# A change to a kernel

A Trainium2 kernel in Tile. Each change is traced through the code before it is run; then its result is given, and at the end why.

## The inputs

The reference program's inputs, by name, type and shape:

~~~text
x: float32 [2708, 256]
adj: float32 [2708, 2708]
L0_gnn_W: float32 [256, 256]
L0_gnn_B: float32 [256]
L0_ffn_Wg: float32 [256, 8]
L0_ffn_bg: float32 [8]
L0_ffn_W1: float32 [8, 256, 1024]
L0_ffn_b1: float32 [8, 1024]
L0_ffn_W2: float32 [8, 1024, 256]
L0_ffn_b2: float32 [8, 256]
L1_gnn_W: float32 [256, 256]
L1_gnn_b: float32 [256]
L1_ffn_W1: float32 [256, 1024]
L1_ffn_b1: float32 [1024]
L1_ffn_Wg: float32 [1024, 8]
L1_ffn_bg: float32 [8]
L1_ffn_Wd: float32 [8, 1024, 256]
L1_ffn_bd: float32 [8, 256]
L2_gnn_W: float32 [256, 256]
L2_gnn_attn_src: float32 [1, 256]
L2_gnn_attn_dst: float32 [1, 256]
L2_ffn_Wr: float32 [256, 8]
L2_ffn_br: float32 [8]
L2_ffn_W1: float32 [8, 256, 512]
L2_ffn_b1: float32 [8, 512]
L2_ffn_W2: float32 [8, 512, 256]
L2_ffn_b2: float32 [8, 256]
L2_ffn_gamma: float32 [256]
L2_ffn_beta: float32 [256]
L3_gnn_W: float32 [256, 256]
L3_gnn_a_l: float32 [4, 64]
L3_gnn_a_r: float32 [4, 64]
L3_ffn_weight: float32 [256, 256]
L3_ffn_bias: float32 [256]
~~~

## The kernel

This version passes the check below.

~~~python
from contextlib import ExitStack
import concourse.bass as bass
import concourse.tile as tile
from concourse import mybir
from concourse.masks import make_identity
from concourse._compat import with_exitstack
F32 = mybir.dt.float32
BF16 = mybir.dt.bfloat16
U8 = mybir.dt.uint8
AF = mybir.ActivationFunctionType
ALU = mybir.AluOpType
AX = mybir.AxisListType
P = 128
N = 2708
D = 256
DC = D // P
E = 8
NT = (N + P - 1) // P
W = 512
CHUNKS = [(c, min(W, N - c)) for c in range(0, N, W)]
EPS = 1e-5
BIG = 1e30
def rows(t):
    return min(P, N - t * P)
def tiles_of(c0, w):
    return [(t, t * P - c0, rows(t)) for t in range(c0 // P, (c0 + w + P - 1) // P)]
@with_exitstack
def adj_ffn4(ctx: ExitStack, tc: tile.TileContext, a: dict, out: bass.AP):
    nc = tc.nc
    v, s, g, te = nc.vector, nc.scalar, nc.gpsimd, nc.tensor
    const = ctx.enter_context(tc.tile_pool(name="const", bufs=1))
    work = ctx.enter_context(tc.tile_pool(name="work", bufs=3))
    small = ctx.enter_context(tc.tile_pool(name="small", bufs=3))
    psum = ctx.enter_context(tc.tile_pool(name="psum", bufs=3, space=bass.MemoryType.PSUM))
    def ps_tmp():
        return psum.tile([P, W], F32, tag="tmp", name="ps_tmp")
    def ps_acc():
        return psum.tile([P, W], F32, tag="acc", name="ps_acc", bufs=5)
    ident = const.tile([P, P], F32, name="ident")
    make_identity(nc, ident)
    neg1 = const.tile([P, 1], F32, name="neg1")
    v.memset(neg1, -1.0)
    ones = const.tile([P, 1], F32, name="ones")
    v.memset(ones, 1.0)
    ones_bf = const.tile([P, 1], BF16, name="ones_bf")
    v.memset(ones_bf, 1.0)
    rev = const.tile([P, 1, E], F32, name="rev")
    g.iota(rev[:, 0, :], pattern=[[-1, E]], base=E, channel_multiplier=0,
           allow_small_or_imprecise_dtypes=True)
    x = const.tile([P, NT, D], F32, name="x")
    for t in range(NT):
        nc.sync.dma_start(x[: rows(t), t, :], a["x"][t * P : t * P + rows(t), :])
    def row_bc(pool, name, n):
        ap = a[name]
        t = pool.tile([P, n], F32, name=name)
        g.dma_start(t, bass.AP(tensor=ap.tensor, offset=ap.offset, ap=[[0, P], [1, n]]))
        return t
    def mat(pool, name, n):
        t = pool.tile([P, DC, n], F32, name=name)
        g.dma_start(t, a[name].rearrange("(c p) n -> p c n", p=P))
        return t
    def ln_stats(src):
        mv = small.tile([P, NT, 2], F32, name="mv", bufs=2)
        v.memset(mv[:, NT - 1, :], 0.0)
        for t in range(NT):
            r = rows(t)
            st = small.tile([P, 6], F32, name="st")
            v.bn_stats(st[:r], src[:r, t, :])
            v.bn_aggr(mv[:r, t, :], st[:r])
        rstd = small.tile([P, NT], F32, name="rstd", bufs=2)
        v.tensor_scalar(rstd, mv[:, :, 1], EPS, None, op0=ALU.add)
        s.activation(rstd, rstd, AF.Sqrt)
        v.reciprocal(rstd, rstd)
        return mv, rstd
    def norm(dst, src, t, st):
        mv, rstd = st
        r = rows(t)
        v.tensor_scalar(dst, src[:r, t, :], mv[:r, t, 0:1], rstd[:r, t : t + 1],
                        op0=ALU.subtract, op1=ALU.mult)
    def layernorm_T(xnT, keep=None):
        st = ln_stats(x)
        for t in range(NT):
            r = rows(t)
            xn = keep[:r, t, :] if keep is not None else work.tile([P, D], F32, name="xn")[:r]
            norm(xn, x, t, st)
            p = ps_tmp()
            for c in range(DC):
                te.transpose(p[:, c * P : c * P + r], xn[:, c * P : (c + 1) * P], ident[:r, :r])
            s.copy(xnT[:, :, t * P : t * P + r],
                   p[:, : DC * P].rearrange("p (c t) -> p c t", c=DC)[:, :, :r])
    def project(xnT, w_sb, n, emit):
        for t in range(NT):
            r = rows(t)
            p = ps_tmp()
            for c in range(DC):
                te.matmul(p[:r, :n], lhsT=xnT[:, c, t * P : t * P + r], rhs=w_sb[:, c, :],
                          start=(c == 0), stop=(c == DC - 1))
            emit(t, r, p[:r, :n])
    def first_max(gt, vals, nt):
        mx = gt.tile([P, nt, 1], F32, name="g_mx", tag=f"g_mx{nt}")
        v.tensor_reduce(mx, vals, AX.X, ALU.max)
        c = gt.tile([P, nt, E], F32, name="g_c", tag=f"g_c{nt}")
        v.tensor_tensor(c, vals, mx.to_broadcast([P, nt, E]), ALU.is_ge)
        v.tensor_tensor(c, c, rev.to_broadcast([P, nt, E]), ALU.mult)
        cm = gt.tile([P, nt, 1], F32, name="g_cm", tag=f"g_cm{nt}")
        v.tensor_reduce(cm, c, AX.X, ALU.max)
        oh = gt.tile([P, nt, E], F32, name="g_oh", tag=f"g_oh{nt}")
        v.tensor_tensor(oh, c, cm.to_broadcast([P, nt, E]), ALU.is_equal)
        return oh, mx
    def softmax8(gt, vals, nt):
        mx = gt.tile([P, nt, 1], F32, name="s_mx", tag=f"s_mx{nt}")
        v.tensor_reduce(mx, vals, AX.X, ALU.max)
        e = gt.tile([P, nt, E], F32, name="s_e", tag=f"s_e{nt}")
        v.tensor_tensor(e, vals, mx.to_broadcast([P, nt, E]), ALU.subtract)
        s.activation(e, e, AF.Exp)
        sm = gt.tile([P, nt, 1], F32, name="s_sm", tag=f"s_sm{nt}")
        v.tensor_reduce(sm, e, AX.X, ALU.add)
        v.reciprocal(sm, sm)
        v.tensor_tensor(e, e, sm.to_broadcast([P, nt, E]), ALU.mult)
        return e
    def top2_weights(gt, w, vals, nt):
        oh1, v1 = first_max(gt, vals, nt)
        rest = gt.tile([P, nt, E], F32, name="g_rest", tag=f"g_rest{nt}")
        v.scalar_tensor_tensor(rest, oh1, -BIG, vals, op0=ALU.mult, op1=ALU.add)
        oh2, v2 = first_max(gt, rest, nt)
        e2 = gt.tile([P, nt, 1], F32, name="g_e2", tag=f"g_e2{nt}")
        v.tensor_tensor(e2, v2, v1, ALU.subtract)
        s.activation(e2, e2, AF.Exp)
        w1 = gt.tile([P, nt, 1], F32, name="g_w1", tag=f"g_w1{nt}")
        v.tensor_scalar(w1, e2, 1.0, None, op0=ALU.add)
        v.reciprocal(w1, w1)
        v.tensor_tensor(e2, e2, w1, ALU.mult)
        v.tensor_tensor(oh1, oh1, w1.to_broadcast([P, nt, E]), ALU.mult)
        v.tensor_tensor(oh2, oh2, e2.to_broadcast([P, nt, E]), ALU.mult)
        v.tensor_tensor(w, oh1, oh2, ALU.add)
    def load_expert(wp, l, e, H):
        w1 = wp.tile([P, DC, H], F32, tag="w1", name="w1")
        nc.sync.dma_start(w1, a[f"L{l}_ffn_W1"][e].rearrange("(c p) h -> p c h", p=P))
        w2 = wp.tile([P, H // P, D], F32, tag="w2", name="w2")
        nc.sync.dma_start(w2, a[f"L{l}_ffn_W2"][e].rearrange("(c p) d -> p c d", p=P))
        return w1, w2
    def hidden(hT, xnT, w1, b1, c0, w, HC):
        for f in range(HC):
            p = ps_tmp()
            for c in range(DC):
                te.matmul(p[:, :w], lhsT=w1[:, c, f * P : (f + 1) * P], rhs=xnT[:, c, c0 : c0 + w],
                          start=(c == 0), stop=(c == DC - 1))
            s.activation(hT[:, f, :w], p[:, :w], AF.Gelu, bias=b1(f))
    def experts(l, H, loaded, wp, hp, xnT, b1, b2, wd, nw, acc):
        HC = H // P
        for t in range(NT):
            r = rows(t)
            if t < nw:
                p = ps_tmp()
                te.transpose(p[:E, :r if nw > 1 else P], wd[: r if nw > 1 else P, t, :],
                             ident[: r if nw > 1 else P, : r if nw > 1 else P])
                wT = hp.tile([E, P], F32, name="wT")
                v.tensor_copy(wT[:, : r if nw > 1 else P], p[:E, : r if nw > 1 else P])
                q = ps_tmp()
                te.matmul(q[: r if nw > 1 else P, :D], lhsT=wT[:, : r if nw > 1 else P], rhs=b2,
                          start=True, stop=True)
                bias = q
                if nw == 1:
                    bias = hp.tile([P, D], F32, name="b2w", bufs=1)
                    v.tensor_copy(bias, q[:, :D])
            v.tensor_tensor(acc[:r, t, :], acc[:r, t, :], bias[:r, :D], ALU.add)
        for e in range(E):
            w1, w2 = loaded.pop(0)
            if e + len(loaded) + 1 < E:
                loaded.append(load_expert(wp, l, e + len(loaded) + 1, H))
            for c0, w in CHUNKS:
                hT = hp.tile([P, HC, W], F32, tag="hT", name="hT")
                hidden(hT, xnT, w1, lambda f: b1[:, e, f : f + 1], c0, w, HC)
                for t, k, r in tiles_of(c0, w):
                    p = ps_acc()
                    for f in range(HC):
                        te.matmul(p[:r, :D], lhsT=hT[:, f, k : k + r], rhs=w2[:, f, :],
                                  start=(f == 0), stop=(f == HC - 1))
                    v.scalar_tensor_tensor(acc[:r, t, :], p[:r, :D],
                                           wd[:r, t if nw > 1 else 0, e : e + 1], acc[:r, t, :],
                                           op0=ALU.mult, op1=ALU.add)
    def load_adj(pool, j, c0, w):
        t = pool.tile([P, W], F32, tag="adj", name="adj", bufs=6)
        nc.sync.dma_start(t[: rows(j), :w], a["adjT"][j * P : j * P + rows(j), c0 : c0 + w])
        return t
    deg = const.tile([P, NT], F32, name="deg")
    v.memset(deg, 0.0)
    with tc.tile_pool(name="w0", bufs=2) as wp, tc.tile_pool(name="t0", bufs=1) as tp:
        w_sb = mat(tp, "L0_gnn_W", D)
        b_bc = row_bc(tp, "L0_gnn_B", D)
        wg = mat(tp, "L0_ffn_Wg", E)
        bg = row_bc(tp, "L0_ffn_bg", E)
        b1 = tp.tile([P, E, 1024 // P], F32, name="b1")
        g.dma_start(b1, a["L0_ffn_b1"])
        b2 = tp.tile([E, D], F32, name="b2")
        g.dma_start(b2, a["L0_ffn_b2"])
        xnT = tp.tile([P, DC, N], F32, name="xnT")
        with tc.tile_pool(name="g0", bufs=3) as gp:
            msg = gp.tile([P, NT, D], F32, name="msg", bufs=1)
            layernorm_T(xnT)
            project(xnT, w_sb, D,
                    lambda t, r, p: v.tensor_tensor(msg[:r, t, :], p, b_bc[:r], ALU.add))
            loaded = None
            for c0, w in CHUNKS:
                own = tiles_of(c0, w)
                acc = [ps_acc() for _ in own]
                cs = gp.tile([P, W], F32, name="cs", bufs=2)
                g.memset(cs, 0.0)
                for j in range(NT):
                    r = rows(j)
                    ad = load_adj(gp, j, c0, w)[:r, :w]
                    g.tensor_tensor(cs[:r, :w], cs[:r, :w], ad, ALU.add)
                    rr = gp.tile([P, W], F32, name="rr")[:r, :w]
                    g.tensor_scalar(rr, ad, 0.0, None, op0=ALU.is_equal)
                    g.tensor_tensor(rr, rr, ad, ALU.add)
                    wt = gp.tile([P, W], F32, name="wt")[:r, :w]
                    v.reciprocal(wt, rr)
                    s.activation(wt, wt, AF.Square, bias=neg1[:r])
                    s.activation(wt, wt, AF.Exp, scale=-2.0)
                    v.scalar_tensor_tensor(wt, rr, 1.0, wt, op0=ALU.is_lt, op1=ALU.mult)
                    for (t, k, q), p in zip(own, acc):
                        te.matmul(p[:q, :D], lhsT=wt[:, k : k + q], rhs=msg[:r, j, :],
                                  start=(j == 0), stop=(j == NT - 1))
                if loaded is None:
                    loaded = [load_expert(wp, 0, e, 1024) for e in range(2)]
                for (t, k, q), p in zip(own, acc):
                    v.tensor_tensor(x[:q, t, :], x[:q, t, :], p[:q, :D], ALU.add)
                    d = ps_tmp()
                    te.matmul(d[:q, :1], lhsT=cs[:, k : k + q], rhs=ones, start=True, stop=True)
                    v.tensor_copy(deg[:q, t : t + 1], d[:q, :1])
        with tc.tile_pool(name="h0", bufs=2) as hp:
            layernorm_T(xnT)
            lg = hp.tile([P, NT, E], F32, name="lg", bufs=1)
            v.memset(lg[:, NT - 1, :], 0.0)
            project(xnT, wg, E, lambda t, r, p: v.tensor_tensor(lg[:r, t, :], p, bg[:r], ALU.add))
            wd = hp.tile([P, NT, E], F32, name="wd", bufs=1)
            top2_weights(hp, wd, lg, NT)
            experts(0, 1024, loaded, wp, hp, xnT, b1, b2, wd, NT, x)
    with tc.tile_pool(name="t1", bufs=1) as tp:
        w_sb = mat(tp, "L1_gnn_W", D)
        b_bc = row_bc(tp, "L1_gnn_b", D)
        w1 = mat(tp, "L1_ffn_W1", 1024)
        b1 = tp.tile([P, 1024 // P], F32, name="b1")
        g.dma_start(b1, a["L1_ffn_b1"])
        wg = tp.tile([P, 1024 // P, E], F32, name="wg")
        g.dma_start(wg, a["L1_ffn_Wg"].rearrange("(c p) e -> p c e", p=P))
        bg = row_bc(tp, "L1_ffn_bg", E)
        bd = tp.tile([E, D], F32, name="bd")
        g.dma_start(bd, a["L1_ffn_bd"])
        xnT = tp.tile([P, DC, N], F32, name="xnT")
        wdn = tp.tile([P, 1024 // P, E, D], F32, name="wdn")
        v.tensor_scalar(deg, deg, 1.0, None, op0=ALU.add)
        s.activation(deg, deg, AF.Sqrt)
        v.reciprocal(deg, deg)
        with tc.tile_pool(name="g1", bufs=3) as gp:
            sup = gp.tile([P, NT, D], F32, name="sup", bufs=1)
            layernorm_T(xnT)
            project(xnT, w_sb, D,
                    lambda t, r, p: v.tensor_scalar(sup[:r, t, :], p, deg[:r, t : t + 1], None,
                                                    op0=ALU.mult))
            for c0, w in CHUNKS:
                own = tiles_of(c0, w)
                acc = [ps_acc() for _ in own]
                for j in range(NT):
                    r = rows(j)
                    ad = load_adj(gp, j, c0, w)
                    for t, k, q in own:
                        if t == j:
                            v.tensor_tensor(ad[:r, k : k + r], ad[:r, k : k + r], ident[:r, :r],
                                            ALU.add)
                    for (t, k, q), p in zip(own, acc):
                        te.matmul(p[:q, :D], lhsT=ad[:r, k : k + q], rhs=sup[:r, j, :],
                                  start=(j == 0), stop=(j == NT - 1))
                for (t, k, q), p in zip(own, acc):
                    o = work.tile([P, D], F32, name="o")[:q]
                    v.scalar_tensor_tensor(o, p[:q, :D], deg[:q, t : t + 1], b_bc[:q],
                                           op0=ALU.mult, op1=ALU.add)
                    v.scalar_tensor_tensor(x[:q, t, :], o, 0.0, x[:q, t, :],
                                           op0=ALU.max, op1=ALU.add)
                if c0 < E // 2 * W:
                    for e in (c0 // W * 2, c0 // W * 2 + 1):
                        nc.sync.dma_start(wdn[:, :, e, :],
                                          a["L1_ffn_Wd"][e].rearrange("(c p) d -> p c d", p=P))
        with tc.tile_pool(name="h1", bufs=2) as hp:
            HC = 1024 // P
            layernorm_T(xnT)
            for c0, w in CHUNKS:
                own = tiles_of(c0, w)
                hT = hp.tile([P, HC, W], F32, name="hT")
                hidden(hT, xnT, w1, lambda f: b1[:, f : f + 1], c0, w, HC)
                nt = len(own)
                lg = hp.tile([P, nt, E], F32, name="lg", tag=f"lg{nt}")
                if own[-1][2] < P:
                    v.memset(lg, 0.0)
                for t, k, q in own:
                    p = ps_tmp()
                    for f in range(HC):
                        te.matmul(p[:q, :E], lhsT=hT[:, f, k : k + q], rhs=wg[:, f, :],
                                  start=(f == 0), stop=(f == HC - 1))
                    v.tensor_tensor(lg[:q, t - own[0][0], :], p[:q, :E], bg[:q], ALU.add)
                probs = softmax8(hp, lg, nt)
                sel, _ = first_max(hp, probs, nt)
                v.tensor_tensor(sel, sel, probs, ALU.mult)
                for t, k, q in own:
                    n = t - own[0][0]
                    p = ps_tmp()
                    te.transpose(p[:E, :q], sel[:q, n, :], ident[:q, :q])
                    wT = hp.tile([E, P], F32, name="wT")
                    v.tensor_copy(wT[:, :q], p[:E, :q])
                    p = ps_tmp()
                    te.matmul(p[:q, :D], lhsT=wT[:, :q], rhs=bd, start=True, stop=True)
                    v.tensor_tensor(x[:q, t, :], x[:q, t, :], p[:q, :D], ALU.add)
                    for e in range(0, E, 2):
                        p = ps_acc()
                        for f in range(HC):
                            te.matmul(p[:q, : 2 * D], lhsT=hT[:, f, k : k + q],
                                      rhs=wdn[:, f, e : e + 2, :].rearrange("p e d -> p (e d)"),
                                      start=(f == 0), stop=(f == HC - 1))
                        for i in range(2):
                            v.scalar_tensor_tensor(x[:q, t, :], p[:q, i * D : (i + 1) * D],
                                                   sel[:q, n, e + i : e + i + 1], x[:q, t, :],
                                                   op0=ALU.mult, op1=ALU.add)
    mp = ctx.enter_context(tc.tile_pool(name="mask", bufs=1))
    mask = mp.tile([P, NT, N], U8, name="mask")
    diag = mp.tile([P, NT, P], U8, name="diag")
    def elu_add(o, t, q):
        e = work.tile([P, D], F32, name="elu_e")[:q]
        v.tensor_scalar(e, o, 0.0, None, op0=ALU.min)
        s.activation(e, e, AF.Exp)
        v.scalar_tensor_tensor(x[:q, t, :], o, 0.0, x[:q, t, :], op0=ALU.max, op1=ALU.add)
        v.scalar_tensor_tensor(x[:q, t, :], e, -1.0, x[:q, t, :], op0=ALU.add, op1=ALU.add)
    def attention(cp, src, dst, nh, build_mask, gather, finish):
        mx = cp.tile([P, NT, nh], F32, name="mx")
        v.memset(mx, 0.0)
        full = cp.tile([P, NT], F32, name="full")
        v.memset(full, 0.0)
        with tc.tile_pool(name="amax", bufs=2) as ap:
            acc = ap.tile([P, nh, N], F32, name="amx", bufs=1)
            if build_mask:
                least = ap.tile([P, N], BF16, name="least", bufs=1)
            for j in range(NT):
                r = rows(j)
                if build_mask:
                    ad = ap.tile([P, N], F32, name="adrow")
                    nc.sync.dma_start(ad[:r], a["adjT"][j * P : j * P + r, :])
                    v.tensor_scalar(mask[:r, j, :], ad[:r], 0.0, None, op0=ALU.is_gt)
                    dg = work.tile([P, P], F32, name="dg")
                    v.tensor_tensor(dg[:r, :r], ad[:r, j * P : j * P + r], ident[:r, :r], ALU.add)
                    v.tensor_scalar(diag[:r, j, :r], dg[:r, :r], 0.0, None, op0=ALU.is_gt)
                neg = ap.tile([P, N], BF16, name="negrow")
                v.tensor_scalar(neg[:r], mask[:r, j, :], 1.0, BIG, op0=ALU.subtract, op1=ALU.mult)
                for h in range(nh):
                    sc = src[:r, j, h : h + 1]
                    if j == 0:
                        v.tensor_scalar(acc[:r, h, :], neg[:r], sc, None, op0=ALU.add)
                    else:
                        v.scalar_tensor_tensor(acc[:r, h, :], neg[:r], sc, acc[:r, h, :],
                                               op0=ALU.add, op1=ALU.max)
                if build_mask:
                    if j == 0:
                        v.tensor_copy(least, neg)
                    else:
                        v.tensor_tensor(least[:r], least[:r], neg[:r], ALU.min)
            for t in range(NT):
                r = rows(t)
                p = ps_tmp()
                for h in range(nh):
                    te.transpose(p[:r, h * P : (h + 1) * P], acc[:, h, t * P : t * P + r], ident)
                v.tensor_reduce(mx[:r, t, :],
                                p[:r, : nh * P].rearrange("p (h j) -> p h j", h=nh), AX.X, ALU.max)
                if build_mask:
                    p = ps_tmp()
                    te.matmul(p[:r, :1], lhsT=least[:, t * P : t * P + r], rhs=ones_bf,
                              start=True, stop=True)
                    v.tensor_copy(full[:r, t : t + 1], p[:r, :1])
        flat = lambda z: z.rearrange("p t h -> p (t h)")
        v.tensor_tensor(mx, mx, dst, ALU.add)
        v.scalar_tensor_tensor(flat(mx), flat(mx), 0.2, flat(mx), op0=ALU.mult, op1=ALU.max)
        if build_mask:
            v.tensor_scalar(full, full, 0.0, -BIG, op0=ALU.is_ge, op1=ALU.mult)
            v.tensor_tensor(flat(mx), flat(mx), full, ALU.max)
        A = cp.tile([P, NT, nh], F32, name="A")
        v.tensor_tensor(A, dst, mx, ALU.subtract)
        B = cp.tile([P, NT, nh], F32, name="B")
        v.scalar_tensor_tensor(flat(B), flat(dst), 0.2, flat(mx), op0=ALU.mult, op1=ALU.subtract)
        src5 = cp.tile([P, NT, nh], F32, name="src5")
        v.tensor_scalar(src5, src, 0.2, None, op0=ALU.mult)
        with tc.tile_pool(name="aexp", bufs=2) as ap:
            for c0, w in CHUNKS:
                own = tiles_of(c0, w)
                bc = []
                for col, nm in ((A, "Abc"), (B, "Bbc")):
                    b = ap.tile([P, nh, W], F32, name=nm, bufs=2 if nh == 1 else 1)
                    for h in range(nh):
                        p = ps_tmp()
                        for t, k, q in own:
                            te.transpose(p[:, k : k + q], col[:q, t, h : h + 1].to_broadcast([q, P]),
                                         ident[:q, :q])
                        s.copy(b[:, h, :w], p[:, :w])
                    bc.append(b)
                state = None
                for j in range(NT):
                    r = rows(j)
                    neg = ap.tile([P, W], F32, name="neg")
                    v.tensor_scalar(neg[:r, :w], mask[:r, j, c0 : c0 + w], 1.0, BIG,
                                    op0=ALU.subtract, op1=ALU.mult)
                    e = ap.tile([P, nh, W], F32, name="e", bufs=3)
                    for h in range(nh):
                        u = ap.tile([P, W], F32, name="u", bufs=3)
                        s.activation(u[:r, :w], bc[1][:r, h, :w], AF.Identity,
                                     bias=src5[:r, j, h : h + 1])
                        v.scalar_tensor_tensor(e[:r, h, :w], bc[0][:r, h, :w], src[:r, j, h : h + 1],
                                               u[:r, :w], op0=ALU.add, op1=ALU.max)
                    v.tensor_tensor(e[:r, :, :w], e[:r, :, :w],
                                    neg[:r, None, :w].to_broadcast([r, nh, w]), ALU.add)
                    s.activation(e[:r, :, :w], e[:r, :, :w], AF.Exp)
                    state = gather(state, own, w, j, r, e)
                finish(state, own, w, ap)
    with tc.tile_pool(name="w2", bufs=2) as wp, tc.tile_pool(name="t2", bufs=1) as tp:
        w_sb = mat(tp, "L2_gnn_WT", D)
        as_bc = row_bc(tp, "L2_gnn_attn_src", D)
        ad_bc = row_bc(tp, "L2_gnn_attn_dst", D)
        wr = mat(tp, "L2_ffn_Wr", E)
        br = row_bc(tp, "L2_ffn_br", E)
        b1 = tp.tile([P, E, 512 // P], F32, name="b1")
        g.dma_start(b1, a["L2_ffn_b1"])
        b2 = tp.tile([E, D], F32, name="b2")
        g.dma_start(b2, a["L2_ffn_b2"])
        gam = row_bc(tp, "L2_ffn_gamma", D)
        bet = row_bc(tp, "L2_ffn_beta", D)
        loaded = [load_expert(wp, 2, e, 512) for e in range(2)]
        with tc.tile_pool(name="g2", bufs=1) as gp:
            hh = gp.tile([P, NT, D + 1], F32, name="hh")
            v.memset(hh[:, :, D : D + 1], 1.0)
            src = gp.tile([P, NT, 1], F32, name="src")
            dst = gp.tile([P, NT, 1], F32, name="dst")
            v.memset(src, 0.0)
            v.memset(dst, 0.0)
            with tc.tile_pool(name="x2", bufs=1) as xp:
                xnT = xp.tile([P, DC, N], F32, name="xnT")
                layernorm_T(xnT)
                def take(t, r, p):
                    s.copy(hh[:r, t, :D], p)
                    for vec, col in ((as_bc, src), (ad_bc, dst)):
                        o = work.tile([P, D], F32, name="o")
                        v.scalar_tensor_tensor(o[:r], p, 1.0, vec[:r], op0=ALU.mult, op1=ALU.mult,
                                               accum_out=col[:r, t, :])
                project(xnT, w_sb, D, take)
            def gather2(acc, own, w, j, r, e):
                acc = acc or [ps_acc() for _ in own]
                for (t, k, q), p in zip(own, acc):
                    te.matmul(p[:q, : D + 1], lhsT=e[:r, 0, k : k + q], rhs=hh[:r, j, :],
                              start=(j == 0), stop=(j == NT - 1))
                return acc
            def finish2(acc, own, w, ap):
                for (t, k, q), p in zip(own, acc):
                    rs = small.tile([P, 1], F32, name="rs")
                    v.tensor_scalar(rs[:q], p[:q, D : D + 1], 1e-8, None, op0=ALU.add)
                    v.reciprocal(rs[:q], rs[:q])
                    o = work.tile([P, D], F32, name="o")[:q]
                    v.tensor_scalar(o, p[:q, :D], rs[:q], None, op0=ALU.mult)
                    elu_add(o, t, q)
            attention(gp, src, dst, 1, True, gather2, finish2)
        with tc.tile_pool(name="h2", bufs=2) as hp:
            xnT = hp.tile([P, DC, N], F32, name="xnT", bufs=1)
            y = hp.tile([P, NT, D], F32, name="y", bufs=1)
            layernorm_T(xnT, keep=y)
            xb = hp.tile([P, DC], F32, name="xb", bufs=1)
            v.tensor_reduce(xb, xnT, AX.X, ALU.add)
            v.tensor_scalar(xb, xb, 1.0 / N, None, op0=ALU.mult)
            p = ps_tmp()
            for c in range(DC):
                te.matmul(p[:, :E], lhsT=xb[:, c : c + 1].to_broadcast([P, P]), rhs=wr[:, c, :],
                          start=(c == 0), stop=(c == DC - 1))
            lg = hp.tile([P, 1, E], F32, name="lg", bufs=1)
            v.tensor_tensor(lg[:, 0, :], p[:, :E], br, ALU.add)
            rw = softmax8(hp, lg, 1)
            cap = float(-(-N * 5 // (4 * E)))
            sc = hp.tile([P, 1, E], F32, name="sc", bufs=1)
            v.tensor_scalar(sc, rw, float(N), 1e-30, op0=ALU.mult, op1=ALU.max)
            v.reciprocal(sc, sc)
            v.tensor_scalar(sc, sc, cap, 1.0, op0=ALU.mult, op1=ALU.min)
            v.tensor_tensor(rw, rw, sc, ALU.mult)
            rw = softmax8(hp, rw, 1)
            wd = hp.tile([P, 1, E], F32, name="wd", bufs=1)
            top2_weights(hp, wd, rw, 1)
            experts(2, 512, loaded, wp, hp, xnT, b1, b2, wd, 1, y)
            st = ln_stats(y)
            for t in range(NT):
                q = rows(t)
                o = work.tile([P, D], F32, name="o")[:q]
                norm(o, y, t, st)
                v.tensor_tensor(o, o, gam[:q], ALU.mult)
                v.tensor_tensor(o, o, bet[:q], ALU.add)
                v.tensor_tensor(x[:q, t, :], x[:q, t, :], o, ALU.add)
    NH, DK = 4, D // 4
    with tc.tile_pool(name="t3", bufs=1) as tp:
        w_sb = mat(tp, "L3_gnn_WT", D)
        al = row_bc(tp, "L3_gnn_a_l", D)
        ar = row_bc(tp, "L3_gnn_a_r", D)
        wf = mat(tp, "L3_ffn_weightT", D)
        bf = row_bc(tp, "L3_ffn_bias", D)
        with tc.tile_pool(name="g3", bufs=1) as gp:
            wh = gp.tile([P, NT, NH, DK + 1], F32, name="wh")
            v.memset(wh[:, :, :, DK : DK + 1], 1.0)
            src = gp.tile([P, NT, NH], F32, name="src")
            dst = gp.tile([P, NT, NH], F32, name="dst")
            v.memset(src, 0.0)
            v.memset(dst, 0.0)
            with tc.tile_pool(name="x3", bufs=1) as xp:
                xnT = xp.tile([P, DC, N], F32, name="xnT")
                layernorm_T(xnT)
                def take3(t, r, p):
                    s.copy(wh[:r, t, :, :DK], p.rearrange("p (h d) -> p h d", h=NH))
                    for vec, col in ((ar, src), (al, dst)):
                        o = work.tile([P, D], F32, name="o")
                        v.tensor_tensor(o[:r], p, vec[:r], ALU.mult)
                        v.tensor_reduce(col[:r, t, :], o[:r].rearrange("p (h d) -> p h d", h=NH),
                                        AX.X, ALU.add)
                project(xnT, w_sb, D, take3)
            for j in range(NT):
                r = rows(j)
                v.tensor_copy(mask[:r, j, j * P : j * P + r], diag[:r, j, :r])
            def gather3(acc, own, w, j, r, e):
                acc = acc or [ps_acc() for _ in range(NH)]
                for h, p in enumerate(acc):
                    te.matmul(p[: DK + 1, :w], lhsT=wh[:r, j, h, :], rhs=e[:r, h, :w],
                              start=(j == 0), stop=(j == NT - 1))
                return acc
            def finish3(acc, own, w, ap):
                oT = ap.tile([DK + 1, NH, W], F32, name="oT", bufs=1)
                for h, p in enumerate(acc):
                    s.copy(oT[:, h, :w], p[: DK + 1, :w])
                for t, k, q in own:
                    p = ps_tmp()
                    for h in range(NH):
                        te.transpose(p[:q, h * (DK + 1) : (h + 1) * (DK + 1)], oT[:, h, k : k + q],
                                     ident[: DK + 1, : DK + 1])
                    pv = p[:q, : NH * (DK + 1)].rearrange("p (h d) -> p h d", h=NH)
                    rs = small.tile([P, NH, 1], F32, name="rs4")
                    v.reciprocal(rs[:q], pv[:, :, DK : DK + 1])
                    o = work.tile([P, D], F32, name="o")[:q]
                    v.tensor_tensor(o.rearrange("p (h d) -> p h d", h=NH), pv[:, :, :DK],
                                    rs[:q].to_broadcast([q, NH, DK]), ALU.mult)
                    elu_add(o, t, q)
            attention(gp, src, dst, NH, False, gather3, finish3)
        xnT = tp.tile([P, DC, N], F32, name="xnT")
        layernorm_T(xnT)
        def last(t, r, p):
            o = work.tile([P, D], F32, name="o")
            v.tensor_tensor(o[:r], p, bf[:r], ALU.add)
            v.tensor_tensor(o[:r], o[:r], x[:r, t, :], ALU.add)
            nc.sync.dma_start(out[t * P : t * P + r, :], o[:r])
        project(xnT, wf, D, last)
_AS_THEY_ARE = [
    "x", "L0_gnn_W", "L0_gnn_B", "L0_ffn_Wg", "L0_ffn_bg", "L0_ffn_W1", "L0_ffn_W2", "L0_ffn_b2",
    "L1_gnn_W", "L1_gnn_b", "L1_ffn_W1", "L1_ffn_Wg", "L1_ffn_bg", "L1_ffn_Wd", "L1_ffn_bd",
    "L2_gnn_attn_src", "L2_gnn_attn_dst", "L2_ffn_Wr", "L2_ffn_br", "L2_ffn_W1", "L2_ffn_W2",
    "L2_ffn_b2", "L2_ffn_gamma", "L2_ffn_beta", "L3_gnn_a_l", "L3_gnn_a_r", "L3_ffn_bias",
]
def kernel(**inputs):
    import numpy as np
    import concourse.bacc as bacc
    from concourse.bass_utils import run_bass_kernel_spmd
    given = {name: np.asarray(z) for name, z in inputs.items()}
    laid = {name: given[name] for name in _AS_THEY_ARE}
    laid["adjT"] = given["adj"].T
    laid["L2_gnn_WT"] = given["L2_gnn_W"].T
    laid["L3_gnn_WT"] = given["L3_gnn_W"].T
    laid["L3_ffn_weightT"] = given["L3_ffn_weight"].T
    for name in ("L0_ffn_b1", "L2_ffn_b1"):
        laid[name] = given[name].reshape(E, -1, P).transpose(2, 0, 1)
    laid["L1_ffn_b1"] = given["L1_ffn_b1"].reshape(-1, P).T
    nc = bacc.Bacc("TRN2", target_bir_lowering=False, num_devices=1)
    arrays, aps = {}, {}
    for name, z in laid.items():
        z = np.ascontiguousarray(z)
        arrays[f"in_{name}"] = z
        aps[name] = nc.dram_tensor(f"in_{name}", z.shape, mybir.dt.from_np(z.dtype),
                                   kind="ExternalInput").ap()
    out = nc.dram_tensor("out_0", (N, D), F32, kind="ExternalOutput").ap()
    with tile.TileContext(nc) as tc:
        adj_ffn4(tc, aps, out)
    r = run_bass_kernel_spmd(nc, [arrays], core_ids=[0])
    return r.results[0]["out_0"]
~~~

## The check

Each version is built for the chip and then run in the instruction-level simulator with its race detector on. The run must end, and the outputs must be finite and agree with the reference within bounds. A version can fail by a data race, a semaphore race, a deadlock, NaN or inf, wrong values, a read of memory that it has not written, or a refusal by the build. The simulator fills memory that was never written with NaN and refuses most reads of bytes that still belong to an earlier tile. Tile gives a tile its slot at its first write; tiles of one tag take their slots in the order in which the code first writes them, while other ready work may be reordered; a deadlock over slots is found when the kernel is built.

## Change 1, to the kernel above

~~~diff
--- before.py
+++ after.py
@@ -17,6 +17,7 @@
 E = 8
 NT = (N + P - 1) // P
 W = 512
+HALF = NT // 2
 CHUNKS = [(c, min(W, N - c)) for c in range(0, N, W)]
 EPS = 1e-5
 BIG = 1e30
@@ -31,15 +32,21 @@
     const = ctx.enter_context(tc.tile_pool(name="const", bufs=1))
     work = ctx.enter_context(tc.tile_pool(name="work", bufs=3))
     small = ctx.enter_context(tc.tile_pool(name="small", bufs=3))
-    psum = ctx.enter_context(tc.tile_pool(name="psum", bufs=3, space=bass.MemoryType.PSUM))
+    pools = {}
+    def psum_pool(stack, tmp, acc):
+        pools["psum"] = stack.enter_context(
+            tc.tile_pool(name="psum", bufs=1, space=bass.MemoryType.PSUM))
+        pools["tmp"], pools["acc"] = tmp, acc
     def ps_tmp():
-        return psum.tile([P, W], F32, tag="tmp", name="ps_tmp")
+        return pools["psum"].tile([P, W], F32, tag="tmp", name="ps_tmp", bufs=pools["tmp"])
     def ps_acc():
-        return psum.tile([P, W], F32, tag="acc", name="ps_acc", bufs=5)
+        return pools["psum"].tile([P, W], F32, tag="acc", name="ps_acc", bufs=pools["acc"])
     ident = const.tile([P, P], F32, name="ident")
     make_identity(nc, ident)
-    neg1 = const.tile([P, 1], F32, name="neg1")
-    v.memset(neg1, -1.0)
+    neg2 = const.tile([P, 1], F32, name="neg2")
+    v.memset(neg2, -2.0)
+    tiny = const.tile([P, 1], F32, name="tiny")
+    v.memset(tiny, 1e-12)
     ones = const.tile([P, 1], F32, name="ones")
     v.memset(ones, 1.0)
     ones_bf = const.tile([P, 1], BF16, name="ones_bf")
@@ -195,39 +202,47 @@
         b2 = tp.tile([E, D], F32, name="b2")
         g.dma_start(b2, a["L0_ffn_b2"])
         xnT = tp.tile([P, DC, N], F32, name="xnT")
-        with tc.tile_pool(name="g0", bufs=3) as gp:
+        with tc.tile_pool(name="g0", bufs=3) as gp, ExitStack() as sums:
             msg = gp.tile([P, NT, D], F32, name="msg", bufs=1)
-            layernorm_T(xnT)
-            project(xnT, w_sb, D,
-                    lambda t, r, p: v.tensor_tensor(msg[:r, t, :], p, b_bc[:r], ALU.add))
+            with ExitStack() as first:
+                psum_pool(first, 3, 0)
+                layernorm_T(xnT)
+                project(xnT, w_sb, D,
+                        lambda t, r, p: v.tensor_tensor(msg[:r, t, :], p, b_bc[:r], ALU.add))
+            gsum = sums.enter_context(
+                tc.tile_pool(name="gsum", bufs=1, space=bass.MemoryType.PSUM))
             loaded = None
-            for c0, w in CHUNKS:
-                own = tiles_of(c0, w)
-                acc = [ps_acc() for _ in own]
-                cs = gp.tile([P, W], F32, name="cs", bufs=2)
+            for t0 in range(0, NT, HALF):
+                own = [(t, (t - t0) * P, rows(t)) for t in range(t0, t0 + HALF)]
+                c0, w = t0 * P, own[-1][1] + own[-1][2]
+                acc = [gsum.tile([P, 2, D], F32, name="acc2", bufs=HALF // 2 + 1)
+                       for _ in range(HALF // 2 + 1)]
+                cs = gp.tile([P, HALF * P], F32, name="cs", bufs=1)
                 g.memset(cs, 0.0)
                 for j in range(NT):
                     r = rows(j)
-                    ad = load_adj(gp, j, c0, w)[:r, :w]
+                    ad = gp.tile([P, HALF * P], F32, name="adrow", bufs=4)[:r, :w]
+                    nc.sync.dma_start(ad, a["adjT"][j * P : j * P + r, c0 : c0 + w])
                     g.tensor_tensor(cs[:r, :w], cs[:r, :w], ad, ALU.add)
-                    rr = gp.tile([P, W], F32, name="rr")[:r, :w]
-                    g.tensor_scalar(rr, ad, 0.0, None, op0=ALU.is_equal)
-                    g.tensor_tensor(rr, rr, ad, ALU.add)
-                    wt = gp.tile([P, W], F32, name="wt")[:r, :w]
-                    v.reciprocal(wt, rr)
-                    s.activation(wt, wt, AF.Square, bias=neg1[:r])
-                    s.activation(wt, wt, AF.Exp, scale=-2.0)
-                    v.scalar_tensor_tensor(wt, rr, 1.0, wt, op0=ALU.is_lt, op1=ALU.mult)
-                    for (t, k, q), p in zip(own, acc):
-                        te.matmul(p[:q, :D], lhsT=wt[:, k : k + q], rhs=msg[:r, j, :],
-                                  start=(j == 0), stop=(j == NT - 1))
+                    y = gp.tile([P, HALF * P], F32, name="y", bufs=2)[:r, :w]
+                    s.activation(y, ad, AF.Ln, bias=tiny[:r])
+                    s.activation(y, y, AF.Exp, scale=-1.0)
+                    wt = gp.tile([P, HALF * P], F32, name="wt", bufs=3)[:r, :w]
+                    v.scalar_tensor_tensor(wt, y, -2.0, y, op0=ALU.add, op1=ALU.mult)
+                    s.activation(wt, wt, AF.Exp, scale=-2.0, bias=neg2[:r])
+                    v.scalar_tensor_tensor(wt, ad, 1.0, wt, op0=ALU.is_lt, op1=ALU.mult)
+                    for n, (t, k, q) in enumerate(own):
+                        te.matmul(acc[n // 2][:q, n % 2, :], lhsT=wt[:, k : k + q],
+                                  rhs=msg[:r, j, :], start=(j == 0 and n % 2 == 0),
+                                  stop=(j == NT - 1 and (n % 2 == 1 or n == HALF - 1)))
                 if loaded is None:
                     loaded = [load_expert(wp, 0, e, 1024) for e in range(2)]
-                for (t, k, q), p in zip(own, acc):
-                    v.tensor_tensor(x[:q, t, :], x[:q, t, :], p[:q, :D], ALU.add)
-                    d = ps_tmp()
-                    te.matmul(d[:q, :1], lhsT=cs[:, k : k + q], rhs=ones, start=True, stop=True)
-                    v.tensor_copy(deg[:q, t : t + 1], d[:q, :1])
+                for n, (t, k, q) in enumerate(own):
+                    v.tensor_tensor(x[:q, t, :], x[:q, t, :], acc[n // 2][:q, n % 2, :], ALU.add)
+                    d = gsum.tile([P, 1], F32, name="dsum", bufs=1)
+                    te.matmul(d[:q], lhsT=cs[:, k : k + q], rhs=ones, start=True, stop=True)
+                    v.tensor_copy(deg[:q, t : t + 1], d[:q])
+        psum_pool(ctx, 3, 5)
         with tc.tile_pool(name="h0", bufs=2) as hp:
             layernorm_T(xnT)
             lg = hp.tile([P, NT, E], F32, name="lg", bufs=1)
~~~

### Trace

1. The diff, hunk by hunk.
- `HALF = NT // 2`: NT = 22, so HALF = 11.
- The PSUM pool becomes `psum_pool(stack, tmp, acc)` with counts held in `pools`. `neg1` is replaced by `neg2` (-2.0), and `tiny` (1e-12) is added to `const`.
- The layer 0 graph step gets a short-lived `psum` pool (3, 0), then `gsum` with tags `acc2` (6) and `dsum` (1). SBUF tags `adrow`, `y`, `wt`, `cs` are 1408 columns wide. The weight formula changes to Ln/Exp, and two output tiles share one bank.
- The readout uses `acc[n // 2][:q, n % 2, :]` and `dsum`. `psum_pool(ctx, 3, 5)` follows.

2. PSUM banks. The first phase needs 3 banks for `tmp`, and no `ps_acc` is called while its count is 0. `acc2` is [P, 2, 256] F32 = 2048 bytes, exactly one bank. Six tiles and one `dsum` make 7 banks. The later pool needs 3 + 5 = 8. `first` closes before `gsum` opens, and `sums` closes at the end of the `with` before `psum_pool(ctx, 3, 5)`. Peak is 8 of 8.

3. Pool nesting. Is the late `psum` pool, entered into `ctx` while the `w0` and `t0` pools are open, a problem when those close first? It lives in PSUM while they live in SBUF, so no bytes are shared. Among PSUM pools, lifetimes do not overlap. Among SBUF pools the order stays nested. No printed line shows a refusal; this remains a small build risk.

4. Indices. For t0 = 0: t = 0..10, c0 = 0, last k = 1280, q = 128, w = 1408. For t0 = 11: c0 = 1408, t = 11..21, rows(21) = 2708 - 2688 = 20, w = 1300, and 1408 + 1300 = 2708. The last slice, `wt[:, 1280:1300]`, ends at w. All 22 tiles are covered once. n = 10 uses `acc[5]`, half 0; its half 1 is neither written nor read.

5. Does sharing a bank break accumulation? At j = 0, n = 0 has `start` true: the Trainium skill's PSUM page says this clears the bits of the whole 2 KiB bank on the quadrants written. n = 1 then has `start` false, finds its columns' bits clear, and overwrites. Pair members always have q = 128 in both halves; the 20-row tile is alone with n % 2 == 0. At j = 1 and j = 21 both columns have set bits and add. No second `start` reaches the bank in that half. `stop` comes on n odd at j = 21, or on n = 10. The odd matmul must follow the even one at j = 0: both need the same `wt` and `msg`, the code issues even first, and TensorE matmuls start and complete in program order by the same page. The scheduler has no reason to prefer the later of two equally ready ones.

6. Read beside write in one bank: can VectorE read half 0 while TensorE still writes half 1? The x addition for n = 0 follows, in code, all matmuls of j = 21 for both halves. Tile serializes two engines on the same bank within one tensor, so the read waits for both. `dsum` has its own bank, with `bufs=1`: each matmul waits for the preceding `tensor_copy`. Each of the second half's `acc2` tiles starts only after the old tile whose slot it takes has been read.

7. Bank handover from the first `psum` pool to `gsum`: the old `tmp` tiles end with `s.copy` or the `msg` addition. Slot releases depend on those accessors, and allocation of the same bytes falls under the same ordering as SBUF pools. Nothing manual is removed.

8. Weight values. Old: exp(-2(1/a - 1)^2) for a nonzero a < 1, else 0. New: y = exp(-ln(a + 1e-12)) ≈ 1/a; wt = (y - 2)y = y² - 2y; exp(-2wt - 2) = exp(-2(y - 1)²). The formulas agree. For a = 0.5: y = 2, wt = 0, exp(-2), same as before. For a = 1 the `is_lt` gives 0.

9. The explicit zero test is gone: what happens at a = 0? ln(1e-12) = -27.6, y ≈ 1e12, wt ≈ 1e24, below 3.4e38; exp(-2e24) = 0. `is_lt` gives 1, and 1 × 0 = 0. No inf and no NaN. Negative entries would give NaN from Ln, but the kernel treats the adjacency as a nonnegative weight: `is_gt` 0 masks and `Sqrt` of deg + 1. Input values themselves are not printed. Small a such as 0.001 gives wt ≈ 998000, and the result is 0 both ways. Where the weight is not negligible y is a few units, so Ln/Exp table error stays small.

10. Initialisation. `ad`, `y`, `wt` are sliced [:r, :w] at write and read; at j = 21, r = 20 on every operand, `tiny[:r]` and `neg2[:r]` included. `cs` is zeroed over all 128 partitions and 1408 columns, so the 128-partition `lhsT=cs[:, k : k + q]` reads written bytes. `neg1` has no remaining user.

11. Slots and deadlock. `cs` bufs=1: the second memset waits for eleven degree matmuls, which need only earlier GpSimd additions and `dsum`. `wt` bufs=3: half-two matmuls wait for half-one x additions, which need no half-two tile. `adrow` (4) is freed by GpSimd, ScalarE and VectorE reads in the same trip. `load_expert` takes its two slots once, after half one. No cycle forms.

12. SBUF in the changed phase, per partition: common pools about 34912, w0 32768, t0 26112, g0 22528 + 5632 + 22528 + 11264 + 16896 = 78848. The total is 172640, below about 212,800. The tight phase is layer 3: common 34912 (const 23296, work 10752, small 864), mask 62400, t3 with `xnT` 28832, g3 25088, `aexp` 16384 + 4096 + 24576 + 6144 + 8192 = 59392. The total is 210624, about 2,200 under the limit, and the change adds only one 32-byte slot.

13. Operands. GpSimd touches `cs` and `ad` in SBUF only. VectorE x additions read one PSUM input. ScalarE biases are [P, 1] F32. Each matmul output is 256 or 1 columns in one bank.

14. Weighing. The riskiest new access is the odd half's first matmul without `start`; the even half's `start=(j == 0 and n % 2 == 0)`, issued just before over the same bank and quadrants, closes it. What remains is the late pool entered into `ctx` and unseen input signs. The forecast is a pass.

Verdict before the run: it passes the check (chance of passing: 84 in 100).

### Result

The version passed the check. It also gave the right result on a Trainium2 chip.

## Why change 1 passed

A near version produced NaN or inf:

~~~text
NonfiniteError: dt.float32@adrow_432_set:[[1408, 128], [1, 1408]]_acted has 175790 nonfinite elements, 97.53972833806817%
~~~

From that version to this one:

~~~diff
--- before.py
+++ after.py
@@ -46,4 +46,6 @@
     neg2 = const.tile([P, 1], F32, name="neg2")
     v.memset(neg2, -2.0)
+    tiny = const.tile([P, 1], F32, name="tiny")
+    v.memset(tiny, 1e-12)
     ones = const.tile([P, 1], F32, name="ones")
     v.memset(ones, 1.0)
@@ -224,5 +226,5 @@
                     g.tensor_tensor(cs[:r, :w], cs[:r, :w], ad, ALU.add)
                     y = gp.tile([P, HALF * P], F32, name="y", bufs=2)[:r, :w]
-                    s.activation(y, ad, AF.Ln)
+                    s.activation(y, ad, AF.Ln, bias=tiny[:r])
                     s.activation(y, y, AF.Exp, scale=-1.0)
                     wt = gp.tile([P, HALF * P], F32, name="wt", bufs=3)[:r, :w]
@@ -232,5 +234,6 @@
                     for n, (t, k, q) in enumerate(own):
                         te.matmul(acc[n // 2][:q, n % 2, :], lhsT=wt[:, k : k + q],
-                                  rhs=msg[:r, j, :], start=(j == 0), stop=(j == NT - 1))
+                                  rhs=msg[:r, j, :], start=(j == 0 and n % 2 == 0),
+                                  stop=(j == NT - 1 and (n % 2 == 1 or n == HALF - 1)))
                 if loaded is None:
                     loaded = [load_expert(wp, 0, e, 1024) for e in range(2)]
~~~

Two places could most easily have broken, and a line closes each.

The first is a zero in the adjacency. The old code replaced zeros before `v.reciprocal`, and the new code takes a logarithm. `s.activation(y, ad, AF.Ln, bias=tiny[:r])` feeds ln(1e-12), about -27.6. Then y is about 1e12, wt about 1e24, the last `Exp` gives 0, and the `is_lt` factor 1 leaves 0.

The near version had `s.activation(y, ad, AF.Ln)`. Its message names the `adrow` operand "acted", shape 128 by 1408, with 175790 of 180224 values nonfinite, or 97.54 %. That fits a mostly zero matrix whose zeros became -inf, although the message prints no input value.

The second is the shared bank. The Trainium skill's PSUM page says a starting matmul clears the written-bits of the whole 2 KiB bank on the quadrants it writes. With `start=(j == 0)` on both halves, the odd start would clear the even half's bits, and at j = 1 the even sum would be overwritten, losing the j = 0 term. `start=(j == 0 and n % 2 == 0)` prevents this. That loss was not run on its own: the near run is reported only for nonfinite values.

The trace in hindsight. Step 9 decided the case the near run tested, and step 5 closed the bank. Recounted: 7 PSUM banks in the graph step and 8 later; 172640 bytes of SBUF in the changed phase; 210624 in layer 3, about 2,200 under about 212,800. Step 5 rested partly on a guess about the scheduler ("has no reason to prefer the later"), step 7 on unprinted slot handling between pools, and step 9 on nonnegative inputs. The result settles the late `psum_pool(ctx, 3, 5)` build doubt of step 3 and, for this build and these inputs, the other three. Step 14 ranked the bank flag as the riskiest place, while the near message shows the logarithm of zero.

To carry over. When a reciprocal guarded against zero is rewritten through Ln and Exp, follow the value zero through every intermediate. When two accumulation groups interleave in one PSUM bank and quadrant, check that no matmul after the first one issued there carries `start`.
